# A change to a kernel

A Trainium2 kernel in Tile. Each change is traced through the code before it is run; then its result is given, and at the end why.

## The inputs

From the reference program:

~~~python
kernel_name = 'mk_adj_ffn_d1_adj_512_3b07e3'
def setup_inputs(seed: int = 0):
    np.random.seed(seed)
    _w = jnp.asarray
    def _rec_inputs():
        import jax
        import jax.numpy as jnp
        _gk = jax.random.key(seed)
        x = -0.0005207 + 1.001 * jax.random.normal(jax.random.fold_in(_gk, 1), (4096, 512), jnp.float32)
        _w = (1.0 + jnp.arange(4096, dtype=jnp.float32)) ** -0.5
        _w = _w / _w.mean()
        _pij = jnp.clip(0.00390625 * _w[:, None] * _w[None, :], 0.0, 1.0)
        _a = jax.random.uniform(jax.random.fold_in(_gk, 2), (4096, 4096)) < _pij
        _af = _a.astype(jnp.float32)
        adj = _af
        return x, adj
    x, adj = _rec_inputs()
    def _L0_gnn_setup():
        import jax, jax.numpy as jnp
        import numpy as np
        N = 4096
        INPUT_DIM = 512
        KEY_DIM = 64
        OUT_DIM = 512
        N_HEADS = 8
        IDENTITY_BIAS = 0.01
        MASK_VAL = 1e+16
        def _xavier(key, shape, gain=np.sqrt(2.0)):
            std = gain * np.sqrt(2.0 / (shape[-2] + shape[-1]))
            return jax.random.normal(key, shape, dtype=jnp.float32) * np.float32(std)
        key = jax.random.key(seed)
        kx, ka, kk, kq, kv, ko = jax.random.split(key, 6)
        node_matrix = jax.random.normal(kx, (N, INPUT_DIM), dtype=jnp.float32)
        adjacency_matrix = jax.random.bernoulli(ka, 0.01, (N, N)).astype(jnp.float32)
        Wks = _xavier(kk, (N_HEADS, INPUT_DIM, KEY_DIM))
        Wqs = _xavier(kq, (N_HEADS, INPUT_DIM, KEY_DIM))
        Wvs = _xavier(kv, (N_HEADS, INPUT_DIM, KEY_DIM))
        Wo = _xavier(ko, (N_HEADS, KEY_DIM, OUT_DIM))
        return {'node_matrix': node_matrix, 'adjacency_matrix': adjacency_matrix, 'Wks': Wks, 'Wqs': Wqs, 'Wvs': Wvs, 'Wo': Wo}
    _L0_gnn_all = _L0_gnn_setup()
    _L0_gnn_in = {k: v for k, v in _L0_gnn_all.items() if k in ('Wks', 'Wqs', 'Wvs', 'Wo', )}
    del _L0_gnn_all
    def _L0_ffn_setup():
        import jax, jax.numpy as jnp
        import numpy as np
        B, T, D = (4, 2048, 512)
        E, H, K = (8, 512, 2)
        key = jax.random.key(seed)
        ks = jax.random.split(key, 8)
        s_in = 1.0 / np.sqrt(D)
        s_h = 1.0 / np.sqrt(H)
        return {'x': jax.random.normal(ks[0], (B, T, D), dtype=jnp.float32), 'Wg': jax.random.uniform(ks[1], (D, E), jnp.float32, -s_in, s_in), 'bg': jax.random.uniform(ks[2], (E,), jnp.float32, -s_in, s_in), 'W1': jax.random.uniform(ks[3], (E, D, H), jnp.float32, -s_in, s_in), 'b1': jax.random.uniform(ks[4], (E, H), jnp.float32, -s_in, s_in), 'W2': jax.random.uniform(ks[5], (E, H, H), jnp.float32, -s_h, s_h), 'b2': jax.random.uniform(ks[6], (E, H), jnp.float32, -s_h, s_h)}
    _L0_ffn_all = _L0_ffn_setup()
    _L0_ffn_in = {k: v for k, v in _L0_ffn_all.items() if k in ('Wg', 'bg', 'W1', 'b1', 'W2', 'b2', )}
    del _L0_ffn_all
    return {
        "x": x,
        "adj": adj,
        "L0_gnn_Wks": _L0_gnn_in["Wks"],
        "L0_gnn_Wqs": _L0_gnn_in["Wqs"],
        "L0_gnn_Wvs": _L0_gnn_in["Wvs"],
        "L0_gnn_Wo": _L0_gnn_in["Wo"],
        "L0_ffn_Wg": _L0_ffn_in["Wg"],
        "L0_ffn_bg": _L0_ffn_in["bg"],
        "L0_ffn_W1": _L0_ffn_in["W1"],
        "L0_ffn_b1": _L0_ffn_in["b1"],
        "L0_ffn_W2": _L0_ffn_in["W2"],
        "L0_ffn_b2": _L0_ffn_in["b2"],
    }
~~~

## The kernel

This version passes the check below. Parts that the changes do not touch are left out, as marked.

~~~python
from contextlib import ExitStack
import concourse.bass as bass
import concourse.tile as tile
from concourse import mybir
from concourse.bass import ts
from concourse.masks import make_identity
from concourse._compat import with_exitstack
F32 = mybir.dt.float32
BF16 = mybir.dt.bfloat16
I32 = mybir.dt.int32
U16 = mybir.dt.uint16
F16 = mybir.dt.float16
AF = mybir.ActivationFunctionType
ALU = mybir.AluOpType
AX = mybir.AxisListType
PSUM = bass.MemoryType.PSUM
DRAM = bass.MemoryType.DRAM
P = 128
EPS = 1e-5
IDENTITY_BIAS = 0.01
# ... lines 21 to 29 stand in the diff
@with_exitstack
def kernel_body(
    ctx: ExitStack,
# ... lines 33 to 46 left out
):
    nc = tc.nc
    dram = ctx.enter_context(tc.tile_pool(name="dram", bufs=1, space=DRAM))
    flag_d = dram.tile([1, 1], I32, name="flag_d")
    fast(tc, dram, flag_d, x, adj, Wks, Wqs, Wvs, Wo, Wg, bg, W1, b1, W2, b2, out)
    with tc.tile_pool(name="flag", bufs=1) as fp:
        flag = fp.tile([1, 1], I32, name="flag")
        nc.sync.dma_start(out=flag, in_=flag_d)
        bad = nc.values_load(
            flag[:, 0:1], min_val=0, max_val=1,
            skip_runtime_bounds_check_because="a sum of comparisons, at most 1",
# ... lines 58 to 63 left out
def _fast(ctx, tc, dram, flag_d, x, adj, Wks, Wqs, Wvs, Wo, Wg, bg, W1, b1, W2, b2, out):
    nc = tc.nc
    N, D = x.shape
    H, _, KD = Wks.shape
    E, _, HID = W1.shape
    DC = D // P
    HC = HID // P
    NT = N // P
    TB = 512
    TPB = TB // P
    NP = H * KD // P
    HD = H * KD
# ... lines 76 to 82 stand in the diff
    NB = (2 * N + E * (P - 1)) // P
    W = D + 4
    ctx.enter_context(tc.manual_schedule())
    kv_d = dram.tile([N + 1, KVW], I32, name="kv_d")
    q_d = dram.tile([P, NP, N], F32, name="q_d")
    xs_d = dram.tile([E * R + P, W], F32, name="xs_d")
    const = ctx.enter_context(tc.tile_pool(name="const", bufs=1))
    ident = const.tile([P, P], F32, name="ident")
    make_identity(nc, ident)
    eye = const.tile([P, P], F32, name="eye")
    nc.vector.tensor_scalar_mul(eye, ident, float(EYE_GAIN))
    eps = const.tile([P, 1], F32, name="eps")
    nc.vector.memset(eps, EPS)
    bits = const.tile([P, NW, 16], U16, name="bits")
    for k in range(16):
        nc.vector.memset(bits[:, :, k], 1 << k)
    below = const.tile([P, P], BF16, name="below")
# ... lines 100 to 104 left out
    ones = const.tile([P, P], BF16, name="ones")
    nc.vector.memset(ones, 1.0)
    own_words = const.tile([P, NT, NW], U16, name="own_words")
    idx = []
    for g in range(NT // GL):
# ... lines 110 to 118 stand in the diff
    nc.vector.memset(count, 0.0)
    start_e = const.tile([P, E], F32, name="start_e")
    nc.gpsimd.iota(start_e, pattern=[[R, E]], base=0, channel_multiplier=0,
                   allow_small_or_imprecise_dtypes=True)
    before = const.tile([P, E, E], F32, name="before")
# ... lines 124 to 126 left out
    blank = const.tile([P, W], F32, name="blank")
    nc.vector.memset(blank, 0.0)
    nc.gpsimd.iota(blank[:, D : D + 1].bitcast(I32), pattern=[[0, 1]], base=N,
                   channel_multiplier=1)
    def places(g, ind, lp, psp, ptag):
        t0 = g * GL
        F = [P, GL, NT]
# ... lines 134 to 136 left out
        hold = {}
        def wide(a):
            return a.unsqueeze(2).to_broadcast(F)
# ... lines 140 to 181 left out
        def outer():
            rank, shift, base = hold["rank"], hold["shift"], hold["base"]
            place = lp.tile([P, GL, NT], F32, tag="place", name=f"place_{g}")
            part = lp.tile([P, GL, NT], F32, tag="part", name=f"part_{g}")
# ... lines 186 to 216 left out
    def group_lists(g, rp, ohp, psp, ptag):
        T = max(sum(ROOM[g * GL + t]) for t in range(GL))
        B2 = NT // 2
        hold = {"oh": {}}
# ... lines 221 to 242 left out
        def quads(b2):
            if b2 == 0:
                hold["ps"] = psp.tile([P, P], F32, tag=ptag, name=f"list_{g}")
            oh = hold["oh"].pop(b2)
            for k in range(2):
                for t in range(GL):
                    nc.tensor.matmul(
# ... lines 250 to 252 left out
                        skip_group_check=True,
                    )
        def copy():
            l = rp.tile([P, P], F32, tag="l", name=f"l_{g}")
            nc.scalar.copy(l, hold["ps"])
            hold["l"] = l
# ... lines 259 to 273 left out
    with ExitStack() as s1:
        adjp = s1.enter_context(tc.tile_pool(name="adj", bufs=7))
        wp = s1.enter_context(tc.tile_pool(name="wqkv", bufs=1))
        work = s1.enter_context(tc.tile_pool(name="p1", bufs=2))
        lp = s1.enter_context(tc.tile_pool(name="places", bufs=1))
        ohp = s1.enter_context(tc.tile_pool(name="oh", bufs=5))
        rp = s1.enter_context(tc.tile_pool(name="rr", bufs=1))
        ps_t = s1.enter_context(tc.tile_pool(name="ps1t", bufs=1, space=PSUM))
        ps_m = s1.enter_context(tc.tile_pool(name="ps1m", bufs=2, space=PSUM))
        ps_w = s1.enter_context(tc.tile_pool(name="ps1w", bufs=1, space=PSUM))
# ... lines 284 to 309 left out
        def stats(i):
            st = work.tile([P, nc.vector.BN_STATS_DIM], F32, tag="stats", name=f"st_{i}")
# ... lines 312 to 317 left out
        def norm(i):
            mv, rstd = mvs.pop(i)
            nc.vector.reciprocal(rstd, rstd)
            xns[i] = work.tile([P, D], F32, tag="xn", name=f"xn_{i}")
            nc.vector.tensor_scalar(
                xns[i], xts.pop(i), mv[:, 0:1], rstd, op0=ALU.subtract, op1=ALU.mult
            )
        turning = {}
        def turn_x(i, part):
            b, t = divmod(i, TPB)
            if part == 0:
                turning[i] = ps_t.tile([P, DC, P], F32, tag="pt", name=f"pt_{i}")
            pt = turning[i]
# ... lines 331 to 367 left out
        words = wp.tile([P, NT, NT, NW], U16, name="words")
        count2 = wp.tile([P, P, 2], F16, name="count2")
        nc.gpsimd.iota(count2, pattern=[[1, P], [0, 2]], base=0, channel_multiplier=0,
                       allow_small_or_imprecise_dtypes=True)
        val_f = wp.tile([P, GL, 2, NT // 2], F32, name="val_f")
        nc.gpsimd.iota(val_f, pattern=[[0, GL], [0, 2], [P, NT // 2]], base=1,
                       channel_multiplier=1, allow_small_or_imprecise_dtypes=True)
        val = wp.tile([P, GL * NT], F16, name="val")
# ... lines 376 to 384 left out
        for g in range(NT // GL):
            rm = lp.tile([P, GL, 3], F32, name=f"room{g}")
            for t in range(GL):
# ... lines 388 to 393 stand in the diff
        inds, wst = {}, {}
        def masks(h):
            a = ats.pop(h).bitcast(BF16)
# ... lines 397 to 402 left out
            wst[h] = work.tile([P, 512], F32, tag="ws", name=f"ws_{h}")
            nc.scalar.copy(wst[h], pwd)
        def turn_masks(h):
# ... lines 406 to 408 left out
            ws = wst.pop(h)
            pt = ps_w.tile([P, 4, GL, 32], F32, tag="wT", name=f"pwt_{h}")
            for m in range(4):
                nc.tensor.transpose(
                    pt[:, m].rearrange("p t w -> p (t w)"), ws[:, ts(m, P)], ident
                )
            b0 = 4 * c
            nc.scalar.copy(words[:, b0 : b0 + 4, g * GL : (g + 1) * GL, :], pt[:, :, :, :NW])
            nc.vector.tensor_single_scalar(
                inds[g][:, :, :, b0 : b0 + 4].rearrange("p t h b -> p b t h"),
                pt[:, :, :, NW : NW + 2], 0.0, op=ALU.is_gt,
            )
            if c == g:
# ... lines 422 to 425 left out
                nc.scalar.copy(
                    own_words[:, g * GL : (g + 1) * GL, :],
                    words.rearrange("p b i w -> p (b i) w")[
                        :, o0 : o0 + (GL - 1) * (NT + 1) + 1 : NT + 1, :
                    ],
                )
# ... lines 432 to 438 stand in the diff
                    ].bitcast(I32),
                )
        jobs = {}
        def job(n, f, *args):
            jobs.setdefault(n, []).append(lambda: f(*args))
        begins = [0]
        for i in range(NT):
            begins.append(begins[-1] + (2 * DC if i < TPB else 3 * DC))
            s = begins[i]
            if i + 1 < NT:
                job(s + 5, turn_x, i + 1, 0)
                job(s + 6, turn_x, i + 1, 1)
            if i + 2 < NT:
                job(s, stats, i + 2)
                job(s + 3, norm, i + 2)
                job(s + 4, load_x, i + 3)
        for h in range(NHC):
            s = 5 + 5 * h
            job(s, masks, h)
            job(s + 1, load_a, h + 7)
# ... lines 459 to 483 left out
        job(40, extras)
        slot = 0
        def step():
            nonlocal slot
            for f in jobs.pop(slot, []):
                f()
            slot += 1
        def project_q(b, p):
            pq = ps_m.tile([P, TB], F32, tag="mm", name=f"pq_{b}_{p}")
            for c in range(DC):
                step()
                nc.tensor.matmul(
                    pq, w["q"][:, c, ts(p, P)], xTs[b][:, c, :],
                    start=(c == 0), stop=(c == DC - 1),
                )
            qT = work.tile([P, TB], F32, tag="qT", bufs=3, name=f"qT_{b}_{p}")
            nc.scalar.mul(qT, pq, KD ** -0.5)
# ... lines 501 to 507 stand in the diff
                    step()
                    nc.tensor.matmul(
# ... lines 510 to 518 stand in the diff
        for p in range(NP):
            project_q(NT // TPB - 1, p)
        while jobs:
            step()
    tail = ctx.enter_context(tc.tile_pool(name="tail", bufs=1, side="right"))
    wff = ctx.enter_context(tc.tile_pool(name="wff", bufs=1, side="right"))
    w1 = wff.tile([P, E, DC, HID], F32, name="w1")
# ... lines 526 to 580 stand in the diff
            nc.sync.dma_start(out=qs[i], in_=q_d[:, :, ts(i, P)])
        def load_xi(i):
            xs_[i] = mid.tile([P, W], F32, tag="x", bufs=8, name=f"x_{i}")
# ... lines 584 to 681 stand in the diff
        group_of = {i: g for g, m in enumerate(groups) for i in m}
        gst = {}
# ... lines 684 to 690 stand in the diff
            taken.update(n + k for k in range(length))
# ... lines 692 to 730 stand in the diff
                g = group_of[i]
                m = groups[g]
                xi = xs_[i][:, :D]
                nc.vector.tensor_add(xi, xi, hold["py"])
                nc.sync.dma_start(out=out[ts(i, P), :], in_=xi)
                if g not in gst:
                    gst[g] = small.tile([P, 2, 4], F32, tag="mvg", name=f"mvg_{g}")
                k = m.index(i)
# ... lines 739 to 754 stand in the diff
            hold = {}
            def root():
                mv = gst[g]
                var = small.tile([P, 4], F32, tag="var", name=f"var_{g}")
                nc.vector.tensor_scalar_add(var[:, :G], mv[:, 1, :G], EPS)
                half = small.tile([P, 4], I32, tag="half", name=f"half_{g}")
                nc.vector.tensor_single_scalar(
                    half[:, :G], var[:, :G].bitcast(I32), 1, op=ALU.logical_shift_right
                )
                y = small.tile([P, 4], F32, tag="root", name=f"root_{g}")
                nc.vector.tensor_scalar(
                    y[:, :G].bitcast(I32), half[:, :G], -1.0, float(RSQRT_MAGIC),
                    op0=ALU.mult, op1=ALU.add,
                )
                nc.vector.tensor_scalar_mul(var[:, :G], var[:, :G], -0.5)
                for k in range(3):
                    t = small.tile([P, 4], F32, tag="rt", name=f"rt_{g}_{k}")
# ... lines 772 to 782 left out
            def norm(k):
                xi = xs_[m[k]]
                nc.scalar.activation(
                    xi[:, :D], xi[:, :D], AF.Identity, bias=hold["shift"][:, k : k + 1],
                    scale=hold["y"][:, k : k + 1],
                )
                nc.gpsimd.iota(xi[:, D : D + 1].bitcast(I32), pattern=[[0, 1]],
                               base=m[k] * P, channel_multiplier=1)
            def flip(k):
                i = m[k]
                pt = ps_m.tile([P, DC, P], F32, tag="m", name=f"px_{i}")
# ... lines 794 to 809 left out
            def rank():
                l = hold["l"][:, :G]
                F = [P, G, E, E]
                own = l.unsqueeze(3).to_broadcast(F)
# ... lines 814 to 816 left out
                same = small.tile([P, 4, E, E], F32, tag="same", bufs=1, name=f"same_{g}")[:, :G]
# ... lines 818 to 822 left out
            def place():
# ... lines 824 to 826 left out
                upto = small_tile("upto", [5, E], BF16)
# ... lines 828 to 832 left out
            def number_places():
                chosen, upto = hold["chosen"], hold["upto"]
# ... lines 835 to 849 left out
                    hold["slot"] = small.tile(
                        [P, 2, 4], I32, tag="slot_i", bufs=3, name=f"slot_i_{g}"
                    )
# ... lines 853 to 860 left out
                nc.vector.tensor_copy(hold["slot"][:, j, :G], slot[:, j, :G])
# ... lines 862 to 867 left out
            def finish():
# ... lines 869 to 872 left out
                nc.vector.reciprocal(w2_[:, 0, :G], more[:, :G])
# ... lines 874 to 879 left out
            def scatter(k, j):
                nc.gpsimd.memset(tick, 0.0)
                s = nc.gpsimd.indirect_dma_start(
                    out=xs_d,
                    out_offset=bass.IndirectOffsetOnAxis(
                        ap=hold["slot"][:, j, k : k + 1], axis=0
                    ),
                    in_=xs_[m[k]], in_offset=None,
                )
                for t in scatters:
                    tc.declare_no_dep(s.ins, t.ins, reason="other rows")
                scatters.append(s)
            at(n, root)
            n += 1
            last = n
            for k in range(G):
                at(n, lambda k=k: norm(k))
                f = reserve(n + 1, 1)
                at(f, lambda k=k: flip(k))
                last = reserve(f + 2, 1)
                at(last, lambda k=k: gate(k))
                n = last
            n = last + 1
            at(n, rank)
            at(n + 1, place)
            n = reserve(n + 2, 2)
            at(n, number_places)
            at(n + 1, keep_places)
            at(n + 2, lambda: pick(0))
            at(n + 3, lambda: pick(1))
            at(n + 4, weigh)
            at(n + 5, finish)
            n += 6
            for k in range(G):
# ... lines 914 to 920 stand in the diff
            out=wo, in_=Wo.rearrange("h k o -> (h k) o").rearrange("(c p) o -> p c o", p=P)
        )
        S = len(steps)
        issued = 0
        def issue(upto):
            nonlocal issued
# ... lines 927 to 937 stand in the diff
            nonlocal turned
            while turned < min(S, n + 1):
# ... lines 940 to 952 stand in the diff
                    i = steps[n]["i"]
                    load_xi(i)
                    if 2 <= i < 2 + E:
                        nc.sync.dma_start(
                            out=w1[:, i - 2], in_=W1[i - 2].rearrange("(c p) f -> p c f", p=P)
# ... lines 958 to 968 stand in the diff
                w2 = w2p.tile([P, E, HC, D], F32, name="w2")
                for e in range(E):
                    nc.scalar.dma_start(
                        out=w2[:, e], in_=W2[e].rearrange("(c p) f -> p c f", p=P)
                    )
            n += 1
        pn = ps_m.tile([P, E], F32, tag="m", name="pn")
# ... lines 976 to 989 stand in the diff
        nc.vector.tensor_max(badb, fine[:, 1:2], fine[:, 0:1])
        pb = ps_m.tile([P, 1], F32, tag="m", name="pb")
        nc.tensor.matmul(pb, ones, badb, start=True, stop=True)
        bad_i = tail.tile([1, 1], I32, name="bad_i")
        nc.vector.tensor_single_scalar(bad_i, pb[:1], 0.5, op=ALU.is_gt)
        nc.sync.dma_start(out=flag_d, in_=bad_i)
        full = tail.tile([P, NT], F32, name="full")
        nc.gpsimd.iota(full, pattern=[[P, NT]], base=0, channel_multiplier=0,
                       allow_small_or_imprecise_dtypes=True)
        more = tail.tile([P, E, NT], F32, name="more")
        nc.vector.tensor_tensor(
            more, number.unsqueeze(2).to_broadcast([P, E, NT]),
            full.unsqueeze(1).to_broadcast([P, E, NT]), op=ALU.is_gt,
        )
        tiles_e = tail.tile([P, E], F32, name="tiles_e")
        nc.vector.tensor_reduce(tiles_e, more, axis=AX.X, op=ALU.add)
        none = tail.tile([P, E], F32, name="none")
        nc.vector.memset(none, 0.0)
        upto = tail.tile([P, E], F32, name="upto_e")
        nc.vector.tensor_tensor_scan(
            upto, tiles_e, none, initial=0.0, op0=ALU.add, op1=ALU.add
# ... lines 1011 to 1020 left out
        nc.vector.tensor_reduce(expert, past, axis=AX.X, op=ALU.add)
        nc.vector.tensor_mul(past, past, tiles_e.unsqueeze(1).to_broadcast([P, NB, E]))
        first = tail.tile([P, NB], F32, name="first")
        nc.vector.tensor_reduce(first, past, axis=AX.X, op=ALU.add)
# ... lines 1025 to 1042 left out
    for e in range(E):
        last = nc.values_load(
# ... lines 1045 to 1051 left out
    with ExitStack() as s4:
        work = s4.enter_context(tc.tile_pool(name="p4", bufs=2))
        bbp = s4.enter_context(tc.tile_pool(name="bb", bufs=1, side="right"))
        ps_x = s4.enter_context(tc.tile_pool(name="ps_x", bufs=2, space=PSUM))
        ps_h = s4.enter_context(tc.tile_pool(name="ps_h", bufs=2, space=PSUM))
        ps_t = s4.enter_context(tc.tile_pool(name="ps_t", bufs=2, space=PSUM))
        ps_y = s4.enter_context(tc.tile_pool(name="ps_y", bufs=2, space=PSUM))
        bb = bbp.tile([P, 2, E, D], F32, name="bb")
        for k, b_ in enumerate((b1, b2)):
# ... lines 1061 to 1073 left out
        def turn(b):
            pt = ps_x.tile([P, DC, P], F32, tag="x", name=f"pt_e{b}")
# ... lines 1076 to 1095 left out
        def turn_hidden(b):
            pt = ps_t.tile([P, HC, P], F32, tag="t", name=f"pht_{b}")
# ... lines 1098 to 1102 left out
        def second(b):
            py = ps_y.tile([P, D], F32, tag="y", name=f"py_e{b}")
# ... lines 1105 to 1139 left out
def general(ctx, tc, x, adj, Wks, Wqs, Wvs, Wo, Wg, bg, W1, b1, W2, b2, out):
    nc = tc.nc
    N, D = x.shape
    H, _, KD = Wks.shape
    E, _, HID = W1.shape
    DC = D // P
    HC = HID // P
    NT = N // P
    TB = 512
    NTB = N // TB
    TPB = TB // P
    NP = H * KD // P
    QW = 1024
    NQ = N // QW
    GT = 4
    NG = NT // GT
    const = ctx.enter_context(tc.tile_pool(name="const", bufs=1))
    dram = ctx.enter_context(tc.tile_pool(name="dram", bufs=1, space=DRAM))
    ident = const.tile([P, P], F32, name="ident")
# ... lines 1159 to 1177 left out
    def transposed(psum, dst, src, name):
        pt = psum.tile([P, DC, P], F32, tag="pt", name=f"pt_{name}")
# ... lines 1180 to 1182 left out
    with tc.tile_pool(name="kv", bufs=1) as kv:
        kT = kv.tile([P, NP, N], F32, name="kT")
        v = kv.tile([P, NT, H * KD], F32, name="v")
        with tc.tile_pool(name="wqkv", bufs=1) as wp, tc.tile_pool(
            name="p1", bufs=3
        ) as work, tc.tile_pool(name="p1b", bufs=2) as block, tc.tile_pool(
            name="ps1t", bufs=2, space=PSUM
        ) as ps_t, tc.tile_pool(name="ps1", bufs=4, space=PSUM) as ps:
# ... lines 1191 to 1198 left out
            for b in range(NTB):
# ... lines 1200 to 1207 left out
                for p in range(NP):
                    pk = ps.tile([P, TB], F32, tag="mm", name=f"pk_{b}_{p}")
# ... lines 1210 to 1231 left out
        with tc.tile_pool(name="wo", bufs=1) as wop, tc.tile_pool(
            name="adj", bufs=NQ + 1
        ) as adjp, tc.tile_pool(name="sc", bufs=2 * NQ) as scp, tc.tile_pool(
            name="pT", bufs=3
        ) as pTp, tc.tile_pool(name="p2", bufs=2) as work, tc.tile_pool(
            name="p2o", bufs=1
        ) as single, tc.tile_pool(name="small", bufs=3) as small, tc.tile_pool(
            name="ps_s", bufs=2, space=PSUM
        ) as ps_s, tc.tile_pool(name="ps_t", bufs=2, space=PSUM) as ps_t, tc.tile_pool(
            name="ps_o", bufs=1, space=PSUM
        ) as ps_o, tc.tile_pool(name="ps_e", bufs=1, space=PSUM) as ps_e:
            wo = wop.tile([P, NP, D], F32, name="wo")
# ... lines 1244 to 1266 left out
            def scores(i, h):
                pr, r0 = divmod(h * KD, P)
                if h == 0:
                    rinv[i] = work.tile([P, H], F32, tag="rinv", name=f"rinv_{i}")
                s, top = [], None
                for j in range(NQ):
                    pss = ps_s.tile([P, QW], F32, tag="s", name=f"ps_{i}_{h}_{j}")
                    for m in range(QW // 512):
                        nc.tensor.matmul(
                            pss[:, ts(m, 512)],
                            q_in[i][r0 : r0 + KD, pr, :],
                            kT[r0 : r0 + KD, pr, j * QW + m * 512 : j * QW + (m + 1) * 512],
                            start=True, stop=True,
                        )
                    sj = scp.tile([P, QW], F32, tag="s", name=f"s_{i}_{h}_{j}")
                    new = small.tile([P, 1], F32, tag=f"top{j}", name=f"top_{i}_{h}_{j}")
                    nc.vector.tensor_tensor_reduce(
                        out=sj, in0=pss, in1=bias[i][j], scale=1.0,
                        scalar=-3.0e38 if top is None else top,
                        op0=ALU.add, op1=ALU.max, accum_out=new,
                    )
                    top = new
                    s.append(sj)
                neg = small.tile([P, 1], F32, tag="neg", name=f"neg_{i}_{h}")
                nc.vector.tensor_scalar_mul(neg, top, -1.0)
                sums = small.tile([P, NQ], F32, tag="sums", name=f"sums_{i}_{h}")
                for j in range(NQ):
                    nc.scalar.activation(
                        s[j], s[j], AF.Exp, bias=neg, accum_out=sums[:, j : j + 1]
                    )
                total = small.tile([P, 1], F32, tag="total", name=f"total_{i}_{h}")
                nc.vector.reduce_sum(total, sums, axis=AX.X)
                nc.vector.reciprocal(rinv[i][:, h : h + 1], total)
                return s
# ... lines 1301 to 1330 left out
            def project(i, o):
                xt = x_in.pop(i)
                pt = ps_e.tile([P, NP, P], F32, tag="e", name=f"poT_{i}")
                for c in range(NP):
                    nc.tensor.transpose(pt[:, c, :], o[:, ts(c, P)], ident)
                oT = single.tile([P, NP, P], F32, tag="oT", name=f"oT_{i}")
                nc.scalar.copy(oT, pt)
                py = ps_e.tile([P, D], F32, tag="e", name=f"py_{i}")
                for c in range(NP):
                    nc.tensor.matmul(
                        py, oT[:, c, :], wo[:, c, :], start=(c == 0), stop=(c == NP - 1)
                    )
                nc.vector.tensor_add(xt, xt, py)
                nc.gpsimd.dma_start(out=out[ts(i, P), :], in_=xt)
# ... lines 1345 to 1364 left out
    with tc.tile_pool(name="wffn", bufs=1) as wp, tc.tile_pool(name="route", bufs=1) as rp:
# ... lines 1366 to 1385 left out
        before = rp.tile([P, E, E], F32, name="before")
# ... lines 1387 to 1398 left out
        with tc.tile_pool(name="p3", bufs=3) as work, tc.tile_pool(
            name="p3s", bufs=3
        ) as small, tc.tile_pool(name="ps3t", bufs=2, space=PSUM) as ps_t, tc.tile_pool(
            name="ps3", bufs=2, space=PSUM
        ) as ps, tc.tile_pool(name="ps3p", bufs=2, space=PSUM) as ps_p:
# ... lines 1404 to 1425 left out
                same = small.tile([P, E, E], F32, tag="same", name=f"same_{i}")
# ... lines 1427 to 1440 left out
                slot = small.tile([P, 2], F32, tag="slot", name=f"slot_{i}")
# ... lines 1442 to 1475 left out
            full = rp.tile([P, NT], F32, name="full")
# ... lines 1477 to 1487 left out
            upto = rp.tile([P, E], F32, name="upto")
# ... lines 1489 to 1527 left out
        with tc.tile_pool(name="p4", bufs=2) as work, tc.tile_pool(
            name="ps_x", bufs=2, space=PSUM
        ) as ps_x, tc.tile_pool(name="ps_h", bufs=2, space=PSUM) as ps_h, tc.tile_pool(
            name="ps_t", bufs=2, space=PSUM
        ) as ps_t, tc.tile_pool(name="ps_y", bufs=2, space=PSUM) as ps_y:
# ... lines 1533 to 1624 left out
    for i, (shape, dtype) in enumerate(_OUTS):
# ... lines 1626 to 1631 left out
~~~

## The check

Each version is built for the chip and then run in the instruction-level simulator with its race detector on. The run must end, and the outputs must be finite and agree with the reference within bounds. A version can fail by a data race, a semaphore race, a deadlock, NaN or inf, wrong values, a read of memory that it has not written, or a refusal by the build. The simulator fills memory that was never written with NaN and refuses most reads of bytes that still belong to an earlier tile. Tile gives a tile its slot at its first write; tiles of one tag take their slots in the order in which the code first writes them, while other ready work may be reordered; a deadlock over slots is found when the kernel is built.

## Change 1, to the kernel above

~~~diff
--- before.py
+++ after.py
@@ -21,9 +21,9 @@
 MASK_VAL = 1e16
 RSQRT_MAGIC = 0x5F3759DF
 ROOM = [
-    (11, 14, 3), (7, 7, 6), (7, 5, 6), (6, 4, 6), (5, 4, 6), (6, 3, 5), (5, 3, 5), (5, 3, 5),
-    (4, 3, 5), (5, 2, 5), (4, 3, 4), (4, 3, 4), (4, 2, 5), (4, 2, 4), (4, 2, 4), (4, 2, 4),
-    (4, 2, 4), (3, 3, 3), (3, 3, 3), (4, 2, 3), (3, 2, 4), (3, 2, 4), (3, 2, 4), (3, 2, 4),
+    (3, 22, 3), (6, 8, 6), (6, 6, 6), (6, 4, 6), (5, 5, 5), (5, 4, 5), (5, 3, 5), (5, 3, 5),
+    (4, 4, 4), (5, 2, 5), (4, 3, 4), (4, 3, 4), (4, 3, 4), (4, 2, 4), (4, 2, 4), (4, 2, 4),
+    (4, 2, 4), (3, 3, 3), (3, 3, 3), (3, 3, 3), (3, 3, 3), (3, 3, 3), (3, 3, 3), (3, 3, 3),
 ] + [(3, 2, 3)] * 8
 SUM_MIN, SUM_MAX = 1e-20, 1e30
 EYE_GAIN = 1.010050167084168057
@@ -76,7 +76,9 @@
     NW = P // 16
     GL = 4
     CW = 32
-    KVW = 2 * HD + NT * NW // 2
+    VW = KD + 1
+    HV = HD + H * VW
+    KVW = HV + NT * NW // 2
     BIG = 4096.0
     HALF = P // 2
     R = N + P
@@ -110,9 +112,7 @@
         longest = max(sum(ROOM[g * GL + t]) for t in range(GL))
         idx.append(const.tile([P, GL, longest], I32, name=f"idx{g}"))
     over = const.tile([P, NT], F32, name="over")
-    ones_f = const.tile([P, HALF], F32, name="ones_f")
-    nc.vector.memset(ones_f, 1.0)
-    inverses = const.tile([2 * NT, NP * P], F32, name="inverses")
+    inverses = const.tile([P, NT, H], F32, name="inverses")
     wg = const.tile([P, DC, E], F32, name="wg")
     bg_sb = const.tile([P, E], F32, name="bg_sb")
     count = const.tile([P, E], BF16, name="count")
@@ -388,6 +388,9 @@
                 for c in range(3):
                     nc.gpsimd.memset(rm[:, t, c : c + 1], float(P * ROOM[g * GL + t][c]))
             rooms.append(rm)
+        kvrs = [wp.tile([P, HV], F32, name=f"kvr{k}") for k in range(2)]
+        for t in kvrs:
+            nc.gpsimd.memset(t[:, HD:].rearrange("p (h v) -> p h v", v=VW)[:, :, KD:], 1.0)
         zero = wp.tile([1, KVW], I32, name="zero")
         nc.gpsimd.memset(zero, 0)
         nc.gpsimd.dma_start(out=kv_d[0:1, :], in_=zero)
@@ -432,7 +435,7 @@
             if c == NH - 1 and g % 4 == 3:
                 h0 = g // 4 * (NT // 2)
                 nc.scalar.dma_start(
-                    out=kv_d[1:, 2 * HD + h0 * NW // 2 : 2 * HD + (h0 + NT // 2) * NW // 2]
+                    out=kv_d[1:, HV + h0 * NW // 2 : HV + (h0 + NT // 2) * NW // 2]
                     .rearrange("(b p) w -> p b w", p=P),
                     in_=words.rearrange("p b i w -> p b (i w)")[
                         :, :, h0 * NW : (h0 + NT // 2) * NW
@@ -501,7 +504,7 @@
             nc.scalar.dma_start(out=q_d[:, p, ts(b, TB)], in_=qT)
         for i in range(NT):
             b, t = divmod(i, TPB)
-            kvr = work.tile([P, 2 * HD], F32, tag="kvr", name=f"kvr_{i}")
+            kvr = kvrs[i % 2]
             for k, n in enumerate(("k", "v")):
                 pk = ps_m.tile([P, HD], F32, tag="mm", name=f"p{n}_{i}")
                 for c in range(DC):
@@ -510,9 +513,15 @@
                         pk, xTs[b][:, c, ts(t, P)], w[n][:, c, :],
                         start=(c == 0), stop=(c == DC - 1),
                     )
-                nc.scalar.copy(kvr[:, ts(k, HD)], pk)
+                if n == "k":
+                    nc.scalar.copy(kvr[:, :HD], pk)
+                else:
+                    nc.scalar.copy(
+                        kvr[:, HD:].rearrange("p (h v) -> p h v", v=VW)[:, :, :KD],
+                        pk.rearrange("p (h v) -> p h v", v=KD),
+                    )
             nc.scalar.dma_start(
-                out=kv_d[1 + i * P : 1 + (i + 1) * P, : 2 * HD], in_=kvr.bitcast(I32)
+                out=kv_d[1 + i * P : 1 + (i + 1) * P, :HV], in_=kvr.bitcast(I32)
             )
             if b > 0:
                 project_q(b - 1, t)
@@ -526,55 +535,49 @@
     xs_ = {}
     scatters = []
     with ExitStack() as s2:
-        ps_m = s2.enter_context(tc.tile_pool(name="ps_m", bufs=1, space=PSUM))
+        ps_m = s2.enter_context(tc.tile_pool(name="ps_m", bufs=2, space=PSUM))
         ps_o = s2.enter_context(tc.tile_pool(name="ps_o", bufs=1, space=PSUM))
         small = s2.enter_context(tc.tile_pool(name="small", bufs=3, side="right"))
         mid = s2.enter_context(tc.tile_pool(name="mid", bufs=1, side="right"))
         s3 = ExitStack()
-        ps_s = s3.enter_context(tc.tile_pool(name="ps_s", bufs=2, space=PSUM))
-        ps_k = s3.enter_context(tc.tile_pool(name="ps_k", bufs=2, space=PSUM))
-        kvp = s3.enter_context(tc.tile_pool(name="kvp", bufs=9))
+        ps_s = s3.enter_context(tc.tile_pool(name="ps_s", bufs=1, space=PSUM))
+        ps_k = s3.enter_context(tc.tile_pool(name="ps_k", bufs=1, space=PSUM))
+        kvp = s3.enter_context(tc.tile_pool(name="kvp", bufs=13))
         step = s3.enter_context(tc.tile_pool(name="step", bufs=4))
         qp = s3.enter_context(tc.tile_pool(name="qp", bufs=1))
         steps = []
         for i in range(NT):
             ta, tm, tb = ROOM[i]
-            halves = []
-            a_ = [("a", k) for k in range(ta)]
-            b_ = [("b", ta + tm + k) for k in range(tb)]
-            while a_ or b_:
-                if a_:
-                    halves.append(a_.pop(0))
-                if b_:
-                    halves.append(b_.pop(0))
-            order = [("own", None), ("mid", ta)]
-            for k in range(1, tm + 1):
-                upto = len(halves) * k // tm
-                order += halves[len(halves) * (k - 1) // tm : upto]
+            order = [("own", ())]
+            for k in range(max(tm, ta)):
                 if k < tm:
-                    order.append(("mid", ta + k))
+                    order.append(("both", (ta + k,)))
+                if k < ta:
+                    order.append(("split", (k, ta + tm + k)))
             for k, (kind, at) in enumerate(order):
-                steps.append(dict(i=i, kind=kind, at=at, k=k, last=k == len(order) - 1))
+                steps.append(dict(i=i, kind=kind, at=at, k=k, last=k == len(order) - 1,
+                                  kv=[], wv=[], kT=[]))
         later = {}
         def at(n, job):
             later.setdefault(n, []).append(job)
-        def gather(s):
+        def gather(s, x):
             st = steps[s]
-            g = kvp.tile([P, KVW], I32, tag="kv", name=f"kv_{s}")
+            g = kvp.tile([P, KVW], I32, tag="kv", name=f"kv_{s}_{x}")
             i = st["i"]
             if st["kind"] == "own":
                 nc.sync.dma_start(
-                    out=g[:, : 2 * HD], in_=kv_d[1 + i * P : 1 + (i + 1) * P, : 2 * HD]
+                    out=g[:, :HV], in_=kv_d[1 + i * P : 1 + (i + 1) * P, :HV]
                 )
             else:
+                a = st["at"][x]
                 nc.gpsimd.indirect_dma_start(
                     out=g, out_offset=None, in_=kv_d,
                     in_offset=bass.IndirectOffsetOnAxis(
-                        ap=idx[i // GL][:, i % GL, st["at"] : st["at"] + 1], axis=0
+                        ap=idx[i // GL][:, i % GL, a : a + 1], axis=0
                     ),
                 )
-            st["kv"] = g.bitcast(F32)
-            st["wv"] = g[:, 2 * HD :].bitcast(U16)
+            st["kv"].append(g.bitcast(F32))
+            st["wv"].append(g[:, HV:].bitcast(U16))
         qs = {}
         def load_q(i):
             qs[i] = qp.tile([P, NP, P], F32, tag="q", bufs=3, name=f"q_{i}")
@@ -584,98 +587,89 @@
             nc.sync.dma_start(out=xs_[i][:, :D], in_=x[ts(i, P), :])
         def turn(s):
             st = steps[s]
-            g, i = st["kv"], st["i"]
-            pk = ps_k.tile([P, NP, P], F32, tag="k", name=f"pkT_{s}")
-            for p in range(NP):
-                nc.tensor.transpose(pk[:, p, :], g[:, ts(p, P)], ident)
-            kT = step.tile([P, NP, P], F32, tag="kT", name=f"kT_{s}")
-            nc.scalar.copy(kT, pk)
-            st["kT"] = kT
+            i = st["i"]
+            nk = len(st["kv"])
+            pk = ps_k.tile([P, 2, 2, NP, HALF], F32, tag="k", name=f"pkT_{s}")
+            for x, g in enumerate(st["kv"]):
+                for p in range(NP):
+                    for c in range(2):
+                        for r in range(2):
+                            nc.tensor.matmul(
+                                pk[r * KD : (r + 1) * KD, c, x, p, :],
+                                g[c * HALF : (c + 1) * HALF, p * P + r * KD : p * P + (r + 1) * KD],
+                                ident[c * HALF : (c + 1) * HALF, c * HALF : (c + 1) * HALF],
+                                start=True, stop=True,
+                            )
+            kT = step.tile([P, 2, 2, NP, HALF], F32, tag="kT", bufs=3, name=f"kT_{s}")
+            nc.scalar.copy(
+                kT[:, :, :nk].rearrange("p c x j k -> p c (x j k)"),
+                pk[:, :, :nk].rearrange("p c x j k -> p c (x j k)"),
+            )
+            st["kT"] = [kT[:, :, x] for x in range(nk)]
+            t = step.tile([P, NW, 16], U16, tag="t", bufs=6, name=f"t_{s}")
             if st["kind"] == "own":
-                wv, bv = own_words[:, i, :], bits
+                words = [own_words[:, i, :]]
             else:
-                wv = st["wv"][:, i * NW : (i + 1) * NW]
-                bv = bits
-                if st["kind"] == "a":
-                    wv, bv = wv[:, : NW // 2], bits[:, : NW // 2]
-                elif st["kind"] == "b":
-                    wv, bv = wv[:, NW // 2 :], bits[:, NW // 2 :]
-            nw = bv.shape[1]
-            t = step.tile([P, NW, 16], U16, tag="t", bufs=6, name=f"t_{s}")
-            nc.vector.tensor_tensor(
-                t[:, :nw], wv.unsqueeze(2).to_broadcast([P, nw, 16]), bv, op=ALU.bitwise_and
-            )
-            st["t"] = t[:, :nw].rearrange("p w k -> p (w k)")
+                words = [wv[:, i * NW : (i + 1) * NW] for wv in st["wv"]]
+            nw = NW // len(words)
+            for x, wv in enumerate(words):
+                w = slice(x * nw, (x + 1) * nw)
+                nc.vector.tensor_tensor(
+                    t[:, w], wv[:, w].unsqueeze(2).to_broadcast([P, nw, 16]), bits[:, w],
+                    op=ALU.bitwise_and,
+                )
+            st["t"] = t.rearrange("p w k -> p (w k)")
             if st["kind"] == "own":
                 m = step.tile([P, P], F32, tag="m", bufs=2, name=f"m_{s}")
                 nc.vector.scalar_tensor_tensor(
                     m, st["t"], 0.0, eye, op0=ALU.is_gt, op1=ALU.max
                 )
                 st["m"] = m
-        accs, os_ = {}, {}
+        os_ = {}
         def scores(s):
             st = steps[s]
-            i, kind = st["i"], st["kind"]
-            q, kT = qs[i], st["kT"]
-            full = kind in ("own", "mid")
-            nq = P if full else HALF
-            h0 = HALF if kind == "b" else 0
+            q, parts = qs[st["i"]], st["kT"]
+            nq = P // len(parts)
             ps = ps_s.tile([P, 2, HD], F32, tag="s", name=f"ps_{s}")
-            for p in range(NP):
-                for r in range(2):
-                    for c in range(2):
-                        nc.tensor.matmul(
-                            ps[c * HALF : (c + 1) * HALF, r, p * nq : (p + 1) * nq],
-                            kT[r * KD : (r + 1) * KD, p, c * HALF : (c + 1) * HALF],
-                            q[r * KD : (r + 1) * KD, p, h0 : h0 + nq],
-                            start=True, stop=True,
-                        )
-            pr = step.tile([P, H, P], F32, tag="pr", bufs=6, name=f"pr_{s}")
-            shape = [P, H, nq]
-            if full:
-                p3 = pr
-                nc.scalar.activation(
-                    pr.rearrange("p h q -> p (h q)"), ps.rearrange("p r f -> p (r f)"), AF.Exp
-                )
-            else:
-                p3 = pr.rearrange("p h q -> p (h q)")[:, :HD].rearrange("p (h q) -> p h q", q=nq)
-                nc.scalar.activation(
-                    p3.rearrange("p (r a) q -> p r (a q)", r=2), ps[:, :, : HD // 2], AF.Exp
-                )
-            if kind == "own":
-                nc.vector.tensor_mul(p3, p3, st["m"].unsqueeze(1).to_broadcast(shape))
+            for x, kT in enumerate(parts):
+                for p in range(NP):
+                    for r in range(2):
+                        for c in range(2):
+                            nc.tensor.matmul(
+                                ps[c * HALF : (c + 1) * HALF, r,
+                                   p * P + x * nq : p * P + (x + 1) * nq],
+                                kT[r * KD : (r + 1) * KD, c, p, :],
+                                q[r * KD : (r + 1) * KD, p, x * nq : (x + 1) * nq],
+                                start=True, stop=True,
+                            )
+            pr = step.tile([P, H, P], F32, tag="pr", bufs=3, name=f"pr_{s}")
+            nc.scalar.activation(
+                pr.rearrange("p h q -> p (h q)"), ps.rearrange("p r f -> p (r f)"), AF.Exp
+            )
+            if st["kind"] == "own":
+                nc.vector.tensor_mul(pr, pr, st["m"].unsqueeze(1).to_broadcast([P, H, P]))
             else:
                 nc.vector.scalar_tensor_tensor(
-                    p3, st["t"].unsqueeze(1).to_broadcast(shape), 0.0, p3,
+                    pr, st["t"].unsqueeze(1).to_broadcast([P, H, P]), 0.0, pr,
                     op0=ALU.is_gt, op1=ALU.mult,
                 )
-            st["pr"] = p3
-            if kind == "own":
-                accs[i] = mid.tile([P, H, P], F32, tag="acc", bufs=2, name=f"acc_{i}")
-                return
-            acc = accs[i]
-            if st["k"] == 1:
-                nc.vector.tensor_add(acc, p3, steps[s - 1]["pr"])
-            else:
-                part = acc[:, :, h0 : h0 + nq]
-                nc.vector.tensor_add(part, part, p3)
+            st["pr"] = pr
         def values(s):
             st = steps[s]
-            i, kind = st["i"], st["kind"]
-            full = kind in ("own", "mid")
-            if kind == "own":
-                os_[i] = ps_o.tile([P, NP, P], F32, tag="o", name=f"o_{i}")
-            o, g, p3 = os_[i], st["kv"], st["pr"]
-            nq = P if full else HALF
-            h0 = HALF if kind == "b" else 0
+            i = st["i"]
+            if st["k"] == 0:
+                os_[i] = ps_o.tile([P, 2, 512], F32, tag="o", name=f"o_{i}")
+            o, kv, pr = os_[i], st["kv"], st["pr"]
             for h in range(H):
                 p, hd = divmod(h, 2)
-                nc.tensor.matmul(
-                    o[hd * KD : (hd + 1) * KD, p, h0 : h0 + nq],
-                    g[:, HD + h * KD : HD + (h + 1) * KD], p3[:, hd * NP + p, :],
-                    start=(kind == "own" and p == 0), stop=st["last"],
-                    skip_group_check=True,
-                )
+                for c in range(2):
+                    nc.tensor.matmul(
+                        o[c * HALF : (c + 1) * HALF, h // NP, (h % NP) * VW : (h % NP + 1) * VW],
+                        pr[:, hd * NP + p, c * HALF : (c + 1) * HALF],
+                        kv[c % len(kv)][:, HD + h * VW : HD + (h + 1) * VW],
+                        start=(st["k"] == 0 and h % NP == 0), stop=st["last"],
+                        skip_group_check=True,
+                    )
         groups = [list(range(g, g + 4)) for g in range(0, NT - 4, 4)] + [
             [NT - 4, NT - 3], [NT - 2], [NT - 1]
         ]
@@ -684,7 +678,7 @@
         ends = [n for n, st in enumerate(steps) if st["last"]]
         taken = set()
         for n in ends:
-            taken.update((n, n + 1, n + 3, n + 4, n + 5))
+            taken.update((n + 1, n + 2, n + 3, n + 4))
         def reserve(n, length):
             while any(n + k in taken for k in range(length)):
                 n += 1
@@ -692,39 +686,28 @@
             return n
         def end_of(i, n):
             hold = {}
-            def copy_o():
-                o = mid.tile([P, NP, P], F32, tag="osb", name=f"osb_{i}")
-                nc.scalar.copy(o, os_[i])
-                hold["o"] = o
-            def add_up():
-                ps = ps_m.tile([P, NP * P], F32, tag="m", name=f"sums_{i}")
-                for r in range(2):
-                    nc.tensor.matmul(
-                        ps[r * KD : (r + 1) * KD, :], ones_f,
-                        accs[i][:, r * NP : (r + 1) * NP, :].rearrange("p h q -> p (h q)"),
-                        start=True, stop=True,
-                    )
-                hold["sums"] = ps
-            def invert():
-                r = mid.tile([P, NP * P], F32, tag="rb", bufs=1, name=f"rb_{i}")
-                nc.vector.reciprocal(r, hold["sums"])
-                hold["r"] = r
             def scale():
-                on, r = hold["o"], hold["r"]
+                o = os_[i][:, :, : NP * VW].rearrange("p b (h v) -> p b h v", v=VW)
+                r = inverses[:, i].rearrange("p (b h) -> p b h", b=2)
+                nc.vector.reciprocal(r, o[:, :, :, KD])
+                on = mid.tile([P, 2, NP, KD], F32, tag="on", name=f"on_{i}")
                 nc.vector.tensor_mul(
-                    on.rearrange("p c q -> p (c q)"), on.rearrange("p c q -> p (c q)"), r
-                )
-                hold["on"] = on
-                for k in range(2):
-                    nc.sync.dma_start(
-                        out=inverses[2 * i + k : 2 * i + k + 1, :], in_=r[k * KD : k * KD + 1, :]
-                    )
+                    on, o[:, :, :, :KD], r.unsqueeze(3).to_broadcast([P, 2, NP, KD])
+                )
+                hold["on"] = on.rearrange("p b h v -> p (b h v)")
+            def flip_o():
+                pt = ps_m.tile([P, NP, P], F32, tag="m", name=f"po_{i}")
+                for c in range(NP):
+                    nc.tensor.transpose(pt[:, c, :], hold["on"][:, ts(c, P)], ident)
+                oT = mid.tile([P, NP, P], F32, tag="oT", name=f"oT_{i}")
+                nc.scalar.copy(oT, pt)
+                hold["oT"] = oT
             def project(c0):
                 if c0 == 0:
                     hold["py"] = ps_m.tile([P, D], F32, tag="m", name=f"py_{i}")
                 for c in range(c0, c0 + 2):
                     nc.tensor.matmul(
-                        hold["py"], hold["on"][:, c, :], wo[:, c, :],
+                        hold["py"], hold["oT"][:, c, :], wo[:, c, :],
                         start=(c == 0), stop=(c == NP - 1),
                     )
             def residual():
@@ -739,16 +722,14 @@
                 stats = small.tile([P, nc.vector.BN_STATS_DIM], F32, tag="stats", name=f"sb_{i}")
                 nc.vector.bn_stats(stats, xi)
                 nc.vector.bn_aggr(gst[g][:, :, k], stats)
-            copy_o()
-            add_up()
-            at(n + 1, invert)
-            at(n + 2, scale)
-            at(n + 3, lambda: project(0))
-            at(n + 4, lambda: project(2))
-            at(n + 5, residual)
+            scale()
+            at(n + 1, flip_o)
+            at(n + 2, lambda: project(0))
+            at(n + 3, lambda: project(2))
+            at(n + 4, residual)
             g = group_of[i]
             if i == groups[g][-1]:
-                route(g, n + 6)
+                route(g, n + 5)
         def route(g, n):
             m = groups[g]
             G = len(m)
@@ -914,7 +895,7 @@
                 for j in range(2):
                     at(n, lambda k=k, j=j: scatter(k, j))
                     n += 1
-        AHEAD = 8
+        AHEAD = 7
         tick = small.tile([1, 1], F32, bufs=1, name="tick")
         wo = mid.tile([P, NP, D], F32, name="wo")
         nc.scalar.dma_start(
@@ -927,11 +908,9 @@
             while issued < min(upto, S):
                 st = steps[issued]
                 if st["k"] == 0:
-                    if st["i"] == 0:
-                        load_q(0)
-                    if st["i"] + 1 < NT:
-                        load_q(st["i"] + 1)
-                gather(issued)
+                    load_q(st["i"])
+                for x in range(max(1, len(st["at"]))):
+                    gather(issued, x)
                 issued += 1
         turned = 0
         def turn_upto(n):
@@ -940,13 +919,16 @@
                 turn(turned)
                 turned += 1
         issue(AHEAD)
-        turn_upto(4)
-        for n in range(3):
+        turn_upto(3)
+        for n in range(2):
             scores(n)
         n = 0
         while n < S or any(k >= n for k in later):
-            if n + 3 < S:
-                scores(n + 3)
+            if n + 2 < S:
+                scores(n + 2)
+            turn_upto(n + 4)
+            for job in later.pop(n, []):
+                job()
             if n < S:
                 values(n)
                 if n + 3 < S and steps[n + 3]["last"]:
@@ -958,11 +940,7 @@
                         )
                 if steps[n]["last"]:
                     end_of(steps[n]["i"], n)
-            for job in later.pop(n, []):
-                job()
-            if n < S:
                 issue(n + 1 + AHEAD)
-                turn_upto(n + 5)
             if n == S:
                 s3.close()
                 w2p = ctx.enter_context(tc.tile_pool(name="w2p", bufs=1))
@@ -976,14 +954,14 @@
         nc.tensor.matmul(pn, ones, count, start=True, stop=True)
         number = tail.tile([P, E], F32, name="number")
         nc.vector.tensor_copy(number, pn)
-        fl = tail.tile([2 * NT, NP * P], F32, name="fl")
-        nc.vector.tensor_single_scalar(fl, inverses, 1.0 / SUM_MAX, op=ALU.is_ge)
+        inv = inverses.rearrange("p i h -> p (i h)")
+        fl = tail.tile([P, NT * H], F32, name="fl")
+        nc.vector.tensor_single_scalar(fl, inv, 1.0 / SUM_MAX, op=ALU.is_ge)
         nc.vector.scalar_tensor_tensor(
-            fl, inverses, 1.0 / SUM_MIN, fl, op0=ALU.is_le, op1=ALU.mult
+            fl, inv, 1.0 / SUM_MIN, fl, op0=ALU.is_le, op1=ALU.mult
         )
         fine = tail.tile([P, 2], F32, name="fine")
-        nc.vector.memset(fine, 1.0)
-        nc.vector.tensor_reduce(fine[: 2 * NT, 0:1], fl, axis=AX.X, op=ALU.min)
+        nc.vector.tensor_reduce(fine[:, 0:1], fl, axis=AX.X, op=ALU.min)
         nc.vector.tensor_reduce(fine[:, 1:2], over, axis=AX.X, op=ALU.max)
         badb = tail.tile([P, 1], BF16, name="badb")
         nc.vector.tensor_single_scalar(fine[:, 0:1], fine[:, 0:1], 0.5, op=ALU.is_lt)
~~~

### Trace

1. Hunks in order.
- `ROOM`: new triples, every row with ta == tb.
- `VW = 65`, `HV = 512 + 8*65 = 1032`, `KVW = 1032 + 128 = 1160` words.
- `ones_f` goes; `inverses` becomes [P, 32, 8].
- Two persistent `kvrs` tiles get a ones column per head from GpSimd memsets.
- The mask-word DMA offset moves to `HV`; V is copied into 65-wide slots.
- Pools: ps_m 1→2, ps_s 2→1, ps_k 2→1, kvp 9→13. Steps are own / both / split; split gathers two tiles.
- `turn`: matmuls against blocks of `ident` into `pk` [P,2,2,4,64].
- `scores` handles two parts; `acc` goes; `pr` bufs 3.
- `values`: `o` [P,2,512], queries on partitions.
- `taken`, `end_of` (scale, flip_o), `AHEAD = 7`, loop order, `load_q`, the `fl` check.

2. PSUM banks. ps_m: 2 × 1 bank. ps_o: [P,2,512] fp32 = 4096 B, 2 banks. ps_s: 2 banks. ps_k: 2·2·4·64 = 1024 fp32, 2 banks. Sum 8 of 8, which fits exactly. `pn` and `pb` reuse tag m.

3. SBUF in the attention phase. kvp: 1160·4 = 4640 B × 13 = 60320 B, against 9 × 4608 = 41472 B, +18848 B. kT: 3 × 4096 against 4 × 2048, +4096 B. pr: 3 × 4096 against 6 × 4096, −12288 B. acc −8192, osb −2048, rb −2048; on +2048, oT +2048. inverses 1024 against 2048, ones_f −256. Net of these +1184 B, before `fl` in `tail`, 1024 against 2048. In phase 1, kvrs 2 × 4128 replace 2 × 4096, +64 B. The total cannot be formed, since pools are left out.

4. Who writes `kv_d`? Row 0: `zero` of [1, KVW]. Rows 1..N: columns [:1032] from `kvr`, columns 1032..1159 from two `words` DMAs of 64 words each (h0 = 0, 16). In `kvr`, K fills [:512], the V copy fills `[:, :, :KD]` of each 65-slot and the memset fills `[:, :, KD:]`. All 1032 columns are written before the first DMA. The own gather writes only `[:HV]`, and own reads `own_words`, K and V only.

5. Are two row tiles writing one bank in `turn`? The row tile is c: `g[c*HALF:...]` and `ident[c*HALF:..., c*HALF:...]` both start at partition 64c. The output `pk[r*KD:(r+1)*KD, c, x, p, :]` has c as its outermost free index, 512 fp32 each, so c = 0 writes bank 0 and c = 1 bank 1. The Trainium skill's page "PSUM — Partial Sum Buffer" forbids different row tiles in one bank at once and permits different column tiles; r is the column tile here. Each matmul is start and stop, so cleared bits lose no sum. Result: pk[r·64+d, c, x, p, key] = K of key c·64+key, head 2p+r. The copy reads `[:, :, :nk]`, exactly the x that were written.

6. `scores`. Row tile r goes to bank r of `ps`; column tile c is the key half on partitions. `kT[r*KD:, c, p, :]` is [64 d, 64 keys]. With nq = 128 columns p·128..+128 are written; with split, nq = 64, x = 0 and x = 1 together cover the same 128. All 1024 columns are written before the Exp. `pr` index r·4+p holds head 2p+r. Split mask: nw = 4, `t[:, 0:4]` from tile 0's words 0..3, `t[:, 4:8]` from tile 1's words 4..7, the same halves that kinds a and b used.

7. `values`. For h: p, hd = divmod(h,2), `pr[:, hd*NP+p]` is head h, V slot h. c is the query half, and `kv[c % len(kv)]` takes tile 1 for c = 1 in split. K = 128, one row tile. `start` is set at k == 0 for h = 0 and h = 4, for each c: (bank 0, partitions 0–63), (0, 64–127), (1, 0–63), (1, 64–127). The same page says first_mm clears the bank on the written quadrants only, and that later groups in disjoint columns find clear bits and overwrite. Heads 1–3 use columns 65..259, disjoint, so they overwrite in step 0 and accumulate afterwards. Column 64 of each slot sums pr times 1.0; padding rows from row 0 have zero masks.

8. Split indices. `(k, ta+tm+k)` for k < ta needs tb == ta, true in all 32 rows. Tile 0: indices 0–2, 3–24, 25–27, total 28, all used. Whether the new capacities suffice depends on `places`, which is left out; `over` feeds the flag.

9. `scale` and order of heads. `o` (b, h) is head 4b+h, so `on` flattens to (head, v), matching `wo`'s `(h k)` rows after `flip_o`. `reciprocal` reads one PSUM input; `tensor_mul` has PSUM `o` and SBUF `r`. The own step's `eye` keeps sums positive. All 32×8 `inverses` are written before `fl`. `fine[:, 0:1]` now covers 128 partitions, so the dropped memset leaves nothing unwritten.

10. kv slots. At the end of trip n, values ≤ n are issued and gathers reach n+7: live steps n+1..n+7. Tile 0 opens own, both, split ×3 alternating: 1+1+2+1+2+1+2 = 10. For (3,2,3): O B S B S S = 1,1,2,1,2,2; seven steps hold 9 plus at most 2 = 11. For (4,2,4): O B S B S S S = 11. For (5,2,5): O B S B S S S S; window B S B S S S S = 12; S B S S S S then the next O = 12. For (6,4,6): B S B S S S O = 11, S B S B S S S = 12. Peak 12 of 13. The releasing `values` precedes in program order.

11. kT, pr, t, q. Trip n issues scores(n+2), then turn(n+4): live kT n+3, n+4 plus the new one's predecessor released, within 3. Prologue: turn 0..3 precedes scores(0), so kT_0..kT_3 are four tiles on `bufs=3`. kT_3's first write is the ScalarE copy in turn(3), needing kT_0's slot. kT_0 is released by the scores(0) matmuls. On TensorE these come after turn(3)'s matmuls, which need pk (bufs 1) freed by the copy of kT_2, which has a slot. So turn(3) matmuls run, scores(0) matmuls run, kT_0 frees, and the copy proceeds ahead of Exp(0). No cycle: scores(1) needs ps freed by Exp(0), which follows that copy.

12. Correction to step 11's steady count. Trip 0: scores(2), then turn(4): kT_3, kT_4 live, within 3. pr: n, n+1, n+2 = 3 of 3. t: n+3, n+4 of 6. m: one own per ≥6 steps. q: load_q(i) at s−7; tiles are ≥6 steps, q(i−3) is long released.

13. ps_o and ps_m. `scale` is issued right after the last values, before the next tile's first write. ps_m: po at n+1 is copied at once; py lives n+2..n+4; ends are ≥6 apart, and route's reserved slots avoid n+1..n+4. Two buffers cover this. `on` and `oT` (bufs 1) are consumed a step or two later. x tiles: the shorter steps do not change below 6 per tile; route's remainder is left out.

14. Weighing. No certain fault was found. The tightest places are the four kT tiles on three slots in the prologue under `manual_schedule`, resolved because the releasing matmuls do not depend on the waiting copy, and the shared-bank accumulation in `o`, closed by `start=(st["k"] == 0 and h % NP == 0)`. A slot deadlock found at build, or SBUF space, remains the possible failure. The forecast is a pass.

Verdict before the run: it passes the check (chance of passing: 66 in 100).

### Result

The version deadlocked.

~~~text
DeadlockException: Deadlock detected!
Tile x_16_18706 (needed by I-18707, InstDMACopy from kernel.py::587) is waiting for a slot of tag 'x' of pool 'mid' (bufs=8); all of that tag's slots are held by x_10_14804, x_11_15499, x_12_16231, x_13_16861, x_14_17476, x_15_18091, x_8_13397, x_9_14119.
If the tiles on a line above must be live at the same time, raise bufs= for their tag or give some of them another tag.
  line 1606, in kernel: with _tile.TileContext(nc) as tc:
~~~

## Trying a fix

`x_16` waits at its load (`kernel.py::587`) while `x_8` to `x_15` hold all 8 slots. With e the last step of tile 11, tiles 12 to 16 take 8, 7, 7, 7, 7 steps, so `load_xi(16)` runs at e+33. The new `taken` blocks four steps after every end: gates fall at e+13, e+20, e+27, e+34, `number_places` at e+41, and `x_8`'s second scatter at e+48. Shorter tiles under the same blocking set this off. `ps_m` now has two banks, so projection and routing can each use one; `reserve` need only keep routing jobs apart. The second scatter then comes at e+28. Tiles 24 to 28, six steps each, would still load `x_28` at e+27, so the load also moves two steps later. More `bufs` would cost unknown space.

~~~diff
--- before.py
+++ after.py
@@ -678,6 +678,4 @@
         ends = [n for n, st in enumerate(steps) if st["last"]]
         taken = set()
-        for n in ends:
-            taken.update((n + 1, n + 2, n + 3, n + 4))
         def reserve(n, length):
             while any(n + k in taken for k in range(length)):
@@ -932,5 +930,5 @@
             if n < S:
                 values(n)
-                if n + 3 < S and steps[n + 3]["last"]:
+                if n + 1 < S and steps[n + 1]["last"]:
                     i = steps[n]["i"]
                     load_xi(i)
~~~

`x_16` now loads at e+35 and `x_28` at e+29, both after the scatter at e+28, and `residual` still comes five steps after the load. Routing tiles may now meet `po` or `py`, two live tiles of tag m on two buffers, provided that the left-out bodies free theirs within the reserved steps. The short last groups overlap in tags of `small`, whose left-out lifetimes are the main risk, beside a numerical fault hidden so far. A pass is more likely than not. Chance of passing: 68 in 100.

The patched version passed the check.

The run confirms that the two edits together pass; neither ran alone, and no chip ran it. They cure the fault for the check, giving up the `taken` separation and two steps of lead for the `x` and `w1` loads. The proviso on `flip` and `gate` rests on left-out lines. Corrections: "under the same blocking" is false, five steps had been blocked per end; `x_28` at "e+27" counts from tile 23's end; "still comes five steps" had been seven.

## Why change 1 failed

The rule comes from the code: with tag `x` at `bufs=8`, the load of tile i + 8 waits for the last scatter that reads tile i. A scatter that stands later in the code is a deadlock if it in turn depends on that load, directly or through the order of an engine's queue. It does so here: in code order the `residual` of tile 16, which reads `x_16` on VectorE at step 176, stands ahead of the VectorE copy into `hold["slot"]` that the scatters of tile 8 need, since `number_places` comes only at step 177. Before the change tiles 12 to 16 took 12, 11, 11, 11 and 11 steps. That left 53 steps from tile 11's end to `load_xi(16)`, and the scatters of tile 8 came about 36 steps after that end.

On a chip. The build stops while the instructions are being ordered, so no program exists and nothing reaches a chip.

The trace in hindsight. Step 13 went wrong: "x tiles: the shorter steps do not change below 6 per tile; route's remainder is left out." It assumed without a count that the eight `x` slots still covered the routing delay.

The lines that this count needs are printed: `reserve`, `taken`, `route(g, n + 5)`, the `at(...)` chain, the scatter loop and the condition `steps[n + 3]["last"]` before `load_xi(i)`. Running `reserve` by hand for tiles 8 to 11 puts the last scatter of tile 8 at step 184, against the load of tile 16 at step 169.

Step 1 recorded the own / both / split steps without noting that they shorten each tile. Steps 10 to 12 counted lifetimes in tags of the step pipeline, and none of them followed a tile through `route`.

Step 14's two tight places, kT on three slots and the shared-bank `o`, stand unchanged in the patched version, so neither caused this failure. Steps 7, 10 and 11, the last with its steady count as corrected in step 12, on which they and the kv slots rest, hold.

To carry over. When a change alters how many steps a software pipeline spends per tile, recount every tag whose tiles are released by jobs scheduled at step offsets, including tags the diff leaves alone. In straight code, with no `If`, loop or block around either, it is enough that the last access to tile i, here a reader, stands ahead of the first write of tile i + bufs in program order. Where it stands behind and no other slot of the tag can come free, it must be able to run while that write waits, with no data or queue order leading from the write to the reader, as with kT in the prologue.
